# First-group attention normalisation moved into the second group's projection, with new PSUM banks and semaphores for the remaining normalisation

A Trainium2 kernel in raw Bass, reviewed for correctness before it was run.

## The reference

~~~python
import numpy as np
import jax
import jax.numpy as jnp
def _softmax(x, axis=-1):
    return jax.nn.softmax(x, axis=axis)
def _gelu(x):
    return jax.nn.gelu(x, approximate=True)
def _silu(x):
    return jax.nn.silu(x)
def _sigmoid(x):
    return jax.nn.sigmoid(x)
def _layernorm(x, axis=-1, eps=1e-5):
    m = jnp.mean(x, axis=axis, keepdims=True)
    v = jnp.var(x, axis=axis, keepdims=True)
    return (x - m) / jnp.sqrt(v + eps)
def _scatter_add(tgt, idx, src, axis=0):
    return tgt.at[idx].add(src)
def _segment_sum(src, seg, n):
    return jax.ops.segment_sum(src, seg, n)
kernel_name = 'mk_conv_seq_d2_conv_nchw256_17440b'
def setup_inputs(seed: int = 0):
    np.random.seed(seed)
    _w = jnp.asarray
    def _rec_inputs():
        import jax
        import jax.numpy as jnp
        _gk = jax.random.key(seed)
        x = -0.0005207 + 1.001 * jax.random.normal(jax.random.fold_in(_gk, 1), (2, 256, 64, 64), jnp.float32)
        return x
    x = _rec_inputs()
    def _L0_conv_setup():
        import jax, jax.numpy as jnp
        import numpy as np
        B, C, H, W = (2, 256, 64, 64)
        NUM_HEADS = 8
        key = jax.random.key(seed)
        k1, k2, k3 = jax.random.split(key, 3)
        x = jax.random.normal(k1, (B, C, H, W), dtype=jnp.float32)
        w_qkv = jax.random.normal(k2, (3 * C, C), dtype=jnp.float32) * (1.0 / np.sqrt(C))
        w_proj = jax.random.normal(k3, (C, C), dtype=jnp.float32) * (1.0 / np.sqrt(C))
        return {'x': x, 'w_qkv': w_qkv, 'w_proj': w_proj}
    _L0_conv_all = _L0_conv_setup()
    _L0_conv_in = {k: v for k, v in _L0_conv_all.items() if k in ('w_qkv', 'w_proj', )}
    del _L0_conv_all
    def _L1_conv_setup():
        import jax, jax.numpy as jnp
        import numpy as np
        B, C, H, W = (8, 256, 64, 64)
        CM = C // 4
        CI = C - CM
        EPS = 1e-05
        def _conv1x1(t, w, b):
            return jnp.einsum('bchw,oc->bohw', t, w) + b[None, :, None, None]
        def _maxpool2(t):
            b, c, h, w = t.shape
            return t.reshape(b, c, h // 2, 2, w // 2, 2).max(axis=(3, 5))
        key = jax.random.key(seed)
        ks = jax.random.split(key, 12)
        return {'x': jax.random.normal(ks[0], (B, C, H, W), dtype=jnp.float32), 'g_w': jax.random.normal(ks[1], (C, C), dtype=jnp.float32) * 0.05, 'g_b': jax.random.normal(ks[2], (C,), dtype=jnp.float32) * 0.01, 'theta_w': jax.random.normal(ks[3], (CM, CM), dtype=jnp.float32) * 0.1, 'theta_b': jax.random.normal(ks[4], (CM,), dtype=jnp.float32) * 0.01, 'phi_w': jax.random.normal(ks[5], (CM, CI), dtype=jnp.float32) * 0.06, 'phi_b': jax.random.normal(ks[6], (CM,), dtype=jnp.float32) * 0.01, 'W_w': jax.random.normal(ks[7], (C, C), dtype=jnp.float32) * 0.05, 'W_b': jax.random.normal(ks[8], (C,), dtype=jnp.float32) * 0.01, 'bn_gamma': jax.random.normal(ks[9], (C,), dtype=jnp.float32) * 0.1 + 1.0, 'bn_beta': jax.random.normal(ks[10], (C,), dtype=jnp.float32) * 0.01, 'bn_mean': jax.random.normal(ks[11], (C,), dtype=jnp.float32) * 0.1, 'bn_var': jnp.ones((C,), dtype=jnp.float32)}
    _L1_conv_all = _L1_conv_setup()
    _L1_conv_in = {k: v for k, v in _L1_conv_all.items() if k in ('g_w', 'g_b', 'theta_w', 'theta_b', 'phi_w', 'phi_b', 'W_w', 'W_b', 'bn_gamma', 'bn_beta', 'bn_mean', 'bn_var', )}
    del _L1_conv_all
    return {
        "x": x,
        "L0_conv_w_qkv": _L0_conv_in["w_qkv"],
        "L0_conv_w_proj": _L0_conv_in["w_proj"],
        "L1_conv_g_w": _L1_conv_in["g_w"],
        "L1_conv_g_b": _L1_conv_in["g_b"],
        "L1_conv_theta_w": _L1_conv_in["theta_w"],
        "L1_conv_theta_b": _L1_conv_in["theta_b"],
        "L1_conv_phi_w": _L1_conv_in["phi_w"],
        "L1_conv_phi_b": _L1_conv_in["phi_b"],
        "L1_conv_W_w": _L1_conv_in["W_w"],
        "L1_conv_W_b": _L1_conv_in["W_b"],
        "L1_conv_bn_gamma": _L1_conv_in["bn_gamma"],
        "L1_conv_bn_beta": _L1_conv_in["bn_beta"],
        "L1_conv_bn_mean": _L1_conv_in["bn_mean"],
        "L1_conv_bn_var": _L1_conv_in["bn_var"],
    }
def reference(x, L0_conv_w_qkv, L0_conv_w_proj, L1_conv_g_w, L1_conv_g_b, L1_conv_theta_w, L1_conv_theta_b, L1_conv_phi_w, L1_conv_phi_b, L1_conv_W_w, L1_conv_W_b, L1_conv_bn_gamma, L1_conv_bn_beta, L1_conv_bn_mean, L1_conv_bn_var):
    import jax
    import jax.numpy as jnp
    def _L0_conv_ref(x, w_qkv, w_proj):
        import jax, jax.numpy as jnp
        import numpy as np
        B, C, H, W = (2, 256, 64, 64)
        NUM_HEADS = 8
        b, c, h, w = x.shape
        hd = NUM_HEADS
        d = c // hd
        n = h * w
        qkv = jnp.einsum('oc,bchw->bohw', w_qkv, x)
        q, k, v = jnp.split(qkv, 3, axis=1)
        def reshape(t):
            return t.reshape(b, hd, d, n)
        q, k, v = map(reshape, (q, k, v))
        scores = jnp.einsum('bhdi,bhdj->bhij', q, k) / jnp.sqrt(jnp.asarray(d, x.dtype))
        attn = jax.nn.softmax(scores, axis=-1)
        out = jnp.einsum('bhij,bhdj->bhdi', attn, v)
        out = out.reshape(b, c, h, w)
        return jnp.einsum('oc,bchw->bohw', w_proj, out) + x
    def _L1_conv_ref(x, g_w, g_b, theta_w, theta_b, phi_w, phi_b, W_w, W_b, bn_gamma, bn_beta, bn_mean, bn_var):
        import jax, jax.numpy as jnp
        import numpy as np
        B, C, H, W = (8, 256, 64, 64)
        CM = C // 4
        CI = C - CM
        EPS = 1e-05
        def _conv1x1(t, w, b):
            return jnp.einsum('bchw,oc->bohw', t, w) + b[None, :, None, None]
        def _maxpool2(t):
            b, c, h, w = t.shape
            return t.reshape(b, c, h // 2, 2, w // 2, 2).max(axis=(3, 5))
        b, c, h, w = x.shape
        ci = c // 4
        mask_ch = x[:, :ci]
        img_ch = x[:, ci:]
        g_x = _maxpool2(_conv1x1(x, g_w, g_b)).reshape(b, c, -1).transpose(0, 2, 1)
        theta_x = _conv1x1(mask_ch, theta_w, theta_b).reshape(b, ci, -1).transpose(0, 2, 1)
        phi_x = _maxpool2(_conv1x1(img_ch, phi_w, phi_b)).reshape(b, ci, -1)
        f = jnp.einsum('bnc,bcm->bnm', theta_x, phi_x)
        f_div_C = jax.nn.softmax(f, axis=-1)
        y = jnp.einsum('bnm,bmc->bnc', f_div_C, g_x)
        y = y.transpose(0, 2, 1).reshape(b, c, h, w)
        W_y = _conv1x1(y, W_w, W_b)
        inv = jax.lax.rsqrt(bn_var + EPS)
        W_y = (W_y - bn_mean[None, :, None, None]) * (inv * bn_gamma)[None, :, None, None] + bn_beta[None, :, None, None]
        return W_y + x
    def _gn(v, G=32, eps=1e-5):
        B_, C_, H_, W_ = v.shape
        g = v.reshape(B_, G, C_ // G, H_, W_)
        m = jnp.mean(g, axis=(2, 3, 4), keepdims=True)
        s = jnp.var(g, axis=(2, 3, 4), keepdims=True)
        return ((g - m) / jnp.sqrt(s + eps)).reshape(v.shape)
    def _ln_c(v, eps=1e-6):
        m = jnp.mean(v, axis=1, keepdims=True)
        s = jnp.var(v, axis=1, keepdims=True)
        return (v - m) / jnp.sqrt(s + eps)
    def _ln_t(v, eps=1e-5):
        m = jnp.mean(v, axis=-1, keepdims=True)
        s = jnp.var(v, axis=-1, keepdims=True)
        return (v - m) / jnp.sqrt(s + eps)
    def _to_tokens(v):
        B_, C_, H_, W_ = v.shape
        return v.reshape(B_, C_, H_ * W_).transpose(0, 2, 1)
    def _from_tokens(t, like):
        B_, C_, H_, W_ = like.shape
        return t.transpose(0, 2, 1).reshape(B_, C_, H_, W_)
    x = _L0_conv_ref(x, L0_conv_w_qkv, L0_conv_w_proj)
    x = _L1_conv_ref(x, L1_conv_g_w, L1_conv_g_b, L1_conv_theta_w, L1_conv_theta_b, L1_conv_phi_w, L1_conv_phi_b, L1_conv_W_w, L1_conv_W_b, L1_conv_bn_gamma, L1_conv_bn_beta, L1_conv_bn_mean, L1_conv_bn_var)
    return x
_drawn_inputs = setup_inputs
def setup_inputs(seed=0):
    import zlib
    import numpy as np
    out = dict(_drawn_inputs(seed))
    spreads = {'L1_conv_bn_var': (1.0, 0.2)}
    factors = {'L1_conv_g_b': 8.0,
     'L1_conv_theta_b': 8.0,
     'L1_conv_phi_b': 8.0,
     'L1_conv_W_b': 7.242,
     'L1_conv_bn_beta': 6.689}
    for name, (base, spread) in spreads.items():
        noise = np.random.default_rng([zlib.crc32(name.encode()), seed]).standard_normal(out[name].shape)
        drawn = base * np.exp(spread * noise) if base else spread * noise
        out[name] = jnp.asarray(drawn.astype(out[name].dtype))
    for name, factor in factors.items():
        out[name] = (out[name] * factor).astype(out[name].dtype)
    return out
~~~

## The kernel before

This version passed the check below.

Parts that the change does not touch are left out, as marked.

~~~python
from collections import namedtuple
from contextlib import ExitStack
import concourse.bass as bass
from concourse import mybir
ALU = mybir.AluOpType
ACT = mybir.ActivationFunctionType
AX = mybir.AxisListType
F32 = mybir.dt.float32
F16 = mybir.dt.float16
BF16 = mybir.dt.bfloat16
I32 = mybir.dt.int32
B, C, H, W = 2, 256, 64, 64
N = H * W
CT = C // 128
HEADS, D = 8, 32
G = 4
NG = HEADS // G
CH = 512
NC = N // CH
JT = N // 128
CM = C // 4
M = N // 4
MT = M // 128
LP = G * CH // 128
EPS = 1e-5
QS = 16.0
MW = 1024.0
MW1 = 256.0
SCORE1 = 1.0 / (QS * QS)
PS = 1024.0
WS = 256.0
YS = 1.0 / (QS * WS)
LIMIT = 60.0
SCORE = 1.0 / (QS * QS * float(D) ** 0.5)
RING = 8
LAG = 2
SUM_D = [2, 6, 9, 13, 16, 20, 23, 27]
SUM_V = [j for j in range(JT) if j not in SUM_D]
ADDS = len(SUM_V) - 1
PV_FROM = 2
PV_MORE = [8, 14, 20, 26]
def adds_through(j):
    return max(1, sum(1 for t in SUM_V if t <= j) - 1)
def halves_by(i):
    return sum(3 if k in PV_MORE else 2 for k in range(PV_FROM, i + 1))
TERMS = [(0, 0), (0, 1), (1, 0)]
SIDES = [("g", c, k) for c in range(NC) for k in range(CT)] + [("gt", m, 0) for m in range(MT)]
SIDES.insert(16, ("turn", 0, 0))
TURNED = SIDES.index(("turn", 0, 0))
FIRST = 3
SIDES_AT = [[] for _ in range(JT)]
for _s in range(FIRST, len(SIDES)):
    SIDES_AT[(_s - FIRST) * (JT - 1) // (len(SIDES) - FIRST)].append(_s)
assert SUM_V[:2] == [0, 1] and halves_by(JT - 1) == 2 * JT and JT % RING == 0
Part = namedtuple("Part", "tensor tensor_end scalar vector vector_end gpsimd sync sems signals")
KB = 1024
def conv_seq(nc, x, wqkv, wproj, gw, tw, pw, ww, vectors, biases, out, r_dram, r1_dram):
    x_v = x.rearrange("b (t p) n -> b p t n", p=128)
    out_v = out.rearrange("b (t p) n -> b p t n", p=128)
    with ExitStack() as root:
# ... lines 61 to 64 left out
        def sb(ctx, name, shape, dt=F32):
            return ctx.enter_context(nc.sbuf_tensor(unique(name), shape, dt))
        def sem(ctx, name):
            return ctx.enter_context(nc.semaphore(unique(name)))
        scores6 = root.enter_context(nc.psum_tensor("scores6", [128, 6 * CH], F32))
        bank = [scores6[:, i * 3 * CH:(i + 1) * 3 * CH] for i in range(2)]
        psOL = root.enter_context(nc.psum_tensor("psOL", [128, 2 * CH], F32))
        psO, psL = psOL[:, 0:CH], psOL[:, CH:2 * CH]
        def slot(i):
            return scores6[:, (i % 6) * CH:(i % 6 + 1) * CH]
        wq = [sb(root, f"wq_{n}", [128, CT, 3 * C], F16) for n in ("hi", "lo")]
# ... lines 76 to 83 left out
        X = sb(root, "X", [128, CT, N])
        O = sb(root, "O", [128, CT, N])
# ... lines 86 to 88 left out
        L = sb(root, "L", [128, CH])
# ... lines 90 to 97 left out
        RING_AT = 48 * KB
        LATE = 82 * KB
        Q = view(0, (1, 2, N), F16)[:, 0]
        K = view(16 * KB, (1, 2, N), F16)[:, 0]
        V = view(32 * KB, (1, JT, G * D))[:, 0]
        QK = view(0, (2, 2, N), F16)
        Xh = view(RING_AT, (1, CT, N), F16)[:, 0]
        Xl = view(RING_AT + 16 * KB, (1, CT, N), F16)[:, 0]
        sq = [view(80 * KB + 2 * KB * k, (1, 2, CH), BF16)[:, 0] for k in range(2)]
        most = view(84 * KB, (1, 2, CH), BF16)[:, 0]
        top = view(86 * KB, (1, 1, CH), BF16)[:, 0, 0]
        P = view(RING_AT, (1, RING * G, CH))[:, 0]
        acc = view(RING_AT + 64 * KB, (1, G, CH))[:, 0]
        accD = view(RING_AT + 72 * KB, (1, G, CH))[:, 0]
        wq32 = view(RING_AT + 40 * KB, (1, CT, 3 * C))[:, 0]
        cw32 = view(RING_AT + 48 * KB, (1, CT, CM + CM + C))[:, 0]
        tw_sb, pw_sb, gw_sb = cw32[:, 0, 0:CM], cw32[:, :, CM:2 * CM], cw32[:, :, 2 * CM:]
        s_wq = sem(root, "s_wq")
        s_wqs = sem(root, "s_wqs")
        s_w = sem(root, "s_w")
# ... lines 118 to 133 left out
        LOADED = 16 * (len(loads) + len(small))
        SPREAD = 2 + 16 * 2 * G
        once = [s_wq, s_wqs, s_w, s_zero, s_sp, s_id, s_hd, s_cw, s_sq0, s_bn, s_clean, s_past] + s_x
        def load_x(sp, b, c):
            cs = slice(c * CH, (c + 1) * CH)
            sp.dma_start(X[:, :, cs], x_v[b, :, :, cs]).then_inc(s_x[c], 16)
        def end_phase(sems):
            with nc.Block() as block:
                @block.gpsimd
# ... lines 143 to 161 left out
        def sync_setup(sp):
# ... lines 163 to 173 left out
            for r in range(2 * G):
                g, h = divmod(r, G)
                sp.dma_start(spread[32 * g + h:32 * g + h + 1, h * D:(h + 1) * D], ones[0:1, :]).then_inc(s_sp, 16)
        def gpsimd_setup(pool):
            nc.gpsimd.memset(ident[:], 0.0).then_inc(s_id, 1)
# ... lines 179 to 181 left out
        def vector_setup(dve):
            nc.vector.memset(cw32[:, :, 0:CM], 0.0).then_inc(s_zero, 1)
            nc.vector.memset(pw_sb[:, 0, :], 0.0).then_inc(s_zero, 1)
            nc.vector.memset(ones[:], 1.0).then_inc(s_sp, 1)
            nc.vector.memset(spread[:], 0.0).then_inc(s_sp, 1)
            nc.vector.memset(heads[:], 0.0).then_inc(s_hd, 1)
            dve.wait_ge(s_hd, 1)
# ... lines 189 to 192 left out
            nc.vector.scalar_tensor_tensor(out=wq[1][:], in0=wq32, scalar=WS, in1=wq[0][:],
                                           op0=ALU.mult, op1=ALU.subtract).then_inc(s_wqs, 1)
        def scalar_setup(act):
            act.wait_ge(s_wq, 16)
# ... lines 197 to 203 left out
        def vector_weights(dve):
            dve.wait_ge(s_w, LOADED)
            nc.vector.tensor_scalar(sA[:, :, 0], col[:, :, 5], EPS, None, ALU.add).then_inc(s_bn, 1)
            dve.wait_ge(s_bn, 1)
            nc.vector.reciprocal(sA[:, :, 1], sA[:, :, 0]).then_inc(s_bn, 1)
            dve.wait_ge(s_cw, 1)
            nc.vector.scalar_tensor_tensor(out=cw[1][:], in0=cw32, scalar=WS, in1=cw[0][:],
                                           op0=ALU.mult, op1=ALU.subtract).then_inc(s_cw, 1)
        def vector_deviation(dve):
            dve.wait_ge(s_sq0, 1)
            nc.vector.tensor_tensor(sA[:, :, 1], sA[:, :, 0], col[:, :, 2], ALU.mult).then_inc(s_bn, 1)
            nc.vector.tensor_tensor(col[:, :, 6], col[:, :, 1], col[:, :, 4], ALU.subtract).then_inc(s_bn, 1)
            dve.wait_ge(s_bn, 4)
            nc.vector.tensor_tensor(col[:, :, 7], col[:, :, 6], sA[:, :, 1], ALU.mult).then_inc(s_bn, 1)
            dve.wait_ge(s_bn, 5)
            nc.vector.tensor_tensor(sA[:, :, 2], col[:, :, 7], col[:, :, 3], ALU.add).then_inc(s_bn, 1)
            nc.vector.tensor_scalar(sA[:, :, 3], sA[:, :, 1], 1.0 / (PS * QS), None, ALU.mult).then_inc(s_bn, 1)
            dve.wait_ge(s_bn, 7)
        def projection(g):
            s_mm = sem(root, f"s_mm_{g}")
            s_ev = sem(root, f"s_ev_{g}")
            s_hi = sem(root, f"s_hi_{g}")
            s_xh = sem(root, f"s_xh_{g}")
            s_xl = sem(root, f"s_xl_{g}")
            s_sq = sem(root, f"s_sqr_{g}")
            s_nx = sem(root, f"s_nx_{g}")
            s_vm = sem(root, f"s_vm_{g}")
            s_ve = sem(root, f"s_ve_{g}")
            def both_units(c):
                return scores6[:, 3 * c % 6 * CH:(3 * c % 6 + 2) * CH].rearrange("p (k n) -> p k n", n=CH)
            def tensor(pe, between):
                def unit(c, k):
                    w = 3 * c + k
                    if w >= 6:
                        pe.wait_ge(s_ev, c - 1)
                    outs = slice(k * C + g * 128, k * C + (g + 1) * 128)
                    for n, (wp, xp) in enumerate(((0, Xh), (1, Xh), (0, Xl))):
                        if n == 0:
                            pe.wait_ge(s_xh, c + 1)
                        if n == 2:
                            pe.wait_ge(s_xl, c + 1)
                        for t in range(CT):
                            last = nc.tensor.matmul(slot(w), wq[wp][:, t, outs], xp[:, t, c * CH:(c + 1) * CH],
                                                    start=(n == 0 and t == 0), stop=(n == 2 and t == CT - 1))
                    last.then_inc(s_mm, 1)
                def value_unit(c):
                    if c >= 2:
                        pe.wait_ge(s_ve, c - 1)
                    for r in range(4):
                        js = slice((4 * c + r) * 128, (4 * c + r + 1) * 128)
                        for t in range(CT):
                            for n, (xp, wp) in enumerate(((Xh, 0), (Xh, 1), (Xl, 0))):
                                last = nc.tensor.matmul(
                                    slot(3 * c + 2)[:, r * 128:(r + 1) * 128], xp[:, t, js],
                                    wq[wp][:, t, 2 * C + g * 128:2 * C + (g + 1) * 128],
                                    start=(t == 0 and n == 0), stop=(t == CT - 1 and n == 2))
                    last.then_inc(s_vm, 1)
                for c in range(NC):
                    unit(c, 0)
# ... lines 263 to 266 left out
            def scalar(act, loaded, room, q_free):
                def high(c):
                    cs = slice(c * CH, (c + 1) * CH)
                    if loaded:
                        act.wait_ge(s_x[c], loaded)
                    nc.scalar.activation(Xh[:, :, cs], X[:, :, cs], ACT.Copy, scale=QS).then_inc(s_xh, 1)
                if room:
                    room(act)
                high(0)
                for c in range(NC):
                    cs = slice(c * CH, (c + 1) * CH)
                    if c + 1 < NC:
                        high(c + 1)
                    act.wait_ge(s_mm, 2 * c + 2)
                    if c == 0 and q_free:
                        act.wait_ge(*q_free)
                    nc.scalar.activation(QK[:, :, 0, cs], both_units(c), ACT.Copy, scale=1.0 / WS).then_inc(s_hi, 1)
                    if c >= 2:
                        act.wait_ge(s_nx, max(1, c - 2))
                    act.wait_ge(s_hi, c + 1)
                    nc.scalar.activation(sq[c % 2], QK[:, :, 0, cs], ACT.Square).then_inc(s_sq, 1)
                    act.wait_ge(s_vm, c + 1)
                    nc.scalar.activation(V[:, 4 * c:4 * c + 4, :].rearrange("p j n -> p (j n)"), slot(3 * c + 2),
                                         ACT.Copy, scale=1.0 / (QS * WS)).then_inc(s_ve, 1)
            def vector(dve, between):
                def largest(c):
                    dve.wait_ge(s_sq, c + 1)
                    if c >= 2:
                        dve.wait_ge(s_nx, c - 1)
                    nc.vector.tensor_tensor(most, most if c >= 2 else sq[0], sq[c % 2], ALU.max).then_inc(s_nx, 1)
                def low(c):
                    cs = slice(c * CH, (c + 1) * CH)
                    dve.wait_ge(s_xh, c + 1)
                    nc.vector.scalar_tensor_tensor(out=Xl[:, :, cs], in0=X[:, :, cs], scalar=QS, in1=Xh[:, :, cs],
                                                   op0=ALU.mult, op1=ALU.subtract).then_inc(s_xl, 1)
                low(0)
                if between:
                    between(dve)
                for c in range(NC):
                    cs = slice(c * CH, (c + 1) * CH)
                    if c + 1 < NC:
                        low(c + 1)
                    dve.wait_ge(s_hi, c + 1)
                    nc.vector.scalar_tensor_tensor(out=QK[:, :, 1, cs], in0=both_units(c), scalar=1.0 / WS,
                                                   in1=QK[:, :, 0, cs], op0=ALU.mult, op1=ALU.subtract
                                                   ).then_inc(s_ev, 1)
                    if c >= 2:
                        largest(c - 1)
                largest(NC - 1)
                dve.wait_ge(s_nx, NC - 1)
                nc.vector.tensor_tensor(top, most[:, 0, :], most[:, 1, :], ALU.max).then_inc(s_nx, 1)
            sems = [s_mm, s_ev, s_hi, s_xh, s_xl, s_sq, s_nx, s_vm, s_ve]
            signals = dict(ev=s_ev, ve=s_ve, nx=s_nx)
            return Part(tensor, None, scalar, vector, None, None, None, sems, signals)
        def attention(g, ready_for, ahead):
            s_ev, s_ve, s_nx = (ready_for.signals[n] for n in ("ev", "ve", "nx"))
            s_dma = [sem(root, f"s_dma{k}_{g}") for k in range(2)]
            s_ready = sem(root, f"s_ready_{g}")
            s_exp = sem(root, f"s_exp_{g}")
            s_pv = sem(root, f"s_pv_{g}")
            s_add = sem(root, f"s_add_{g}")
            s_sum = sem(root, f"s_sum_{g}")
            s_o_free = sem(root, f"s_o_free_{g}")
# ... lines 330 to 341 left out
            def sums_of_dma(pe, c):
                pe.wait_ge(s_o_free, c + 1)
                for k in range(2):
                    pe.wait_ge(s_dma[k], 16 * len(SUM_D) * (c + 1))
                for h in range(G):
                    last = nc.tensor.matmul(both[h * D:(h + 1) * D, :], ones[:], accD[:, h, :], start=True, stop=False)
                last.then_inc(s_sum, 1)
            def tensor(pe, free):
                def scores(c, j):
# ... lines 351 to 353 left out
                    if c == 0 and j % 4 == 0:
                        pe.wait_ge(s_ev, j // 4 + 1)
                    for n, (kp, qp) in enumerate(TERMS):
                        for h in range(G):
# ... lines 358 to 360 left out
                    last.then_inc(s_ready, 1)
                def values(c, j, lo, hi):
                    if j == 0 and lo == 0 and c:
                        pe.wait_ge(s_l_free, c)
# ... lines 365 to 372 left out
                if free:
                    pe.wait_ge(*free)
                pe.wait_ge(s_ev, NC - 1)
                pe.wait_ge(s_ve, NC - 1)
                scores(0, 0)
                pe.wait_ge(s_ev, NC)
                pe.wait_ge(s_ve, NC)
                for n in range(1, LAG):
                    pe.wait_ge(s_exp, 2 * n - 1)
                    scores(0, n)
                for n in range(NC * JT):
# ... lines 384 to 389 left out
                    if n == 0:
                        pe.wait_ge(s_nx, NC)
                        nc.tensor.matmul(both, heads[:], top, start=True, stop=True).then_inc(s_tr, 1)
                    if n == 1:
                        pe.wait_ge(s_b, 2)
# ... lines 395 to 415 left out
            def slot_free(act, m):
                c, j = divmod(m, JT)
                act.wait_ge(s_pv, m + 1)
                if j in SUM_D:
                    for k in range(2):
                        act.wait_ge(s_dma[k], 16 * (c * len(SUM_D) + SUM_D.index(j) + 1))
                else:
                    act.wait_ge(s_add, c * ADDS + adds_through(j))
            def room(act):
                for m in range(NC * JT - RING, NC * JT - RING + 5):
                    slot_free(act, m)
            def scalar(act):
                for n in range(NC * JT):
                    r = n % RING * G
                    act.wait_ge(s_ready, n + 1)
                    if n >= RING:
                        slot_free(act, n - RING)
                    nc.scalar.activation(P[:, r, :], lead, ACT.Exp, scale=SCORE).then_inc(s_exp, 1)
                    nc.scalar.activation(P[:, r + 1:r + G, :], bank[n % 2].rearrange("p (u n) -> p u n", n=CH),
                                         ACT.Exp, scale=SCORE).then_inc(s_exp, 1)
            def output_out(dve, c):
                dve.wait_ge(s_pv, (c + 1) * JT)
                nc.vector.tensor_copy(O[:, g, c * CH:(c + 1) * CH], both).then_inc(s_o_free, 1)
            def sums_out(dve, c):
                dve.wait_ge(s_sum, (c + 1) * 2)
                if c:
                    dve.wait_ge(s_out, 16 * c)
                elif ahead:
                    dve.wait_ge(ahead.signals["out"], 16 * NC)
                nc.vector.tensor_copy(L[:], both).then_inc(s_l_free, 1)
            def vector(dve, at, room):
                dve.wait_ge(s_tr, 1)
                nc.vector.tensor_reduce(bound[:, 0:1], both, AX.X, ALU.max).then_inc(s_b, 1)
                dve.wait_ge(s_b, 1)
                nc.vector.tensor_tensor(bound[:, 2:3], bound[:, 0:1], bound[:, 0:1], ALU.mult).then_inc(s_b, 1)
                dve.wait_ge(s_tr, 2)
                nc.vector.tensor_reduce(worst[:, at:at + 1], both[0:1, 0:128], AX.X, ALU.max).then_inc(s_b, 1)
                if room:
                    dve.wait_ge(*room)
                for c in range(NC):
                    if c:
                        sums_out(dve, c - 1)
                    for n in range(ADDS):
# ... lines 459 to 470 left out
                        if n == ADDS // 2 and c:
                            dve.wait_ge(s_out, 16 * c)
                            nc.vector.reciprocal(Ls[:, g, c - 1:c, :], Ls[:, g, c - 1:c, :]).then_inc(s_inv, 1)
            def vector_end(dve):
                sums_out(dve, NC - 1)
            def gpsimd(pool, clean):
                for c in range(NC):
# ... lines 478 to 480 left out
                    for i, j in enumerate(SUM_D):
                        for k in range(2):
# ... lines 483 to 486 left out
                            if i == 0:
                                if c:
                                    pool.wait_ge(s_sum, c * 2 - 1)
                                elif ahead:
                                    pool.wait_ge(ahead.signals["sum"], NC * 2 - 1)
                                nc.gpsimd.dma_start(dst, src).then_inc(s_dma[k], 16)
                            else:
                                pool.wait_ge(s_dma[k], 16 * (c * len(SUM_D) + i))
                                nc.gpsimd.dma_start(dst, src, accum_op=ALU.add).then_inc(s_dma[k], 16)
                for k in range(2):
                    pool.wait_ge(s_dma[k], 16 * NC * len(SUM_D))
                pool.dma_reset(range(s_dma[0].num, s_dma[1].num + 1))
            def sync(sp, b, following=None):
                for c in range(NC):
                    if c == NC - 1:
# ... lines 502 to 514 left out
        def second_layer(behind, homes):
# ... lines 516 to 535 left out
            TA = view(LATE, (1, 1, N), F16)[:, 0, 0]
            TB = view(LATE + 8 * KB, (1, 1, N), F16)[:, 0, 0]
            PA = view(LATE + 16 * KB, (1, 1, M), F16)[:, 0, 0]
            PB = view(LATE + 18 * KB, (1, 1, M), F16)[:, 0, 0]
# ... lines 540 to 584 left out
            ROWS = [0, 1, NC - 1, NC]
            q = CH // 4
            SZ = [3, 3, 2]
            NE = len(SZ)
            HALF = JT // 2
            def rows_of(c):
                return 0 if c < ROWS[1] else 1 if c < ROWS[2] else 2
            def two_banks(i):
                k = (i + 1) % 3
                return scores6[:, k * 2 * CH:(k + 1) * 2 * CH]
            def spread_to(c):
                return psOL if c else scores6[:, 4 * CH:6 * CH]
            def side_bank(s):
                return (psO, psL)[s % 2]
            def gpsimd(pool, b, clean):
                if b is not None:
                    pool.wait_ge(behind.signals["sum"], NC * 2)
                nc.gpsimd.memset(TB[CM:128, :].bitcast(F32), 0.0).then_inc(s_pad, 1)
                nc.gpsimd.memset(PB[CM:128, :].bitcast(F32), 0.0).then_inc(s_pad, 1)
                pool.wait_ge(s_pad, 2)
                nc.gpsimd.memset(PB[CM:CM + 1, :], MW1).then_inc(s_pad, 1)
# ... lines 606 to 611 left out
                if clean:
                    pool.wait_ge(s_e0, JT)
                    pool.wait_ge(s_r1, 32)
                    pool.wait_ge(s_row, 32)
                    pool.wait_ge(s_s, 1)
                    pool.wait_ge(s_t, 2)
                    clean(pool)
            def tensor(pe, b, between):
                def broadcast(c):
                    pe.wait_ge(s_rc[rows_of(c)], 16 * NG)
                    if c:
                        pe.wait_ge(s_norm, c)
                    if c == 1 and between:
                        pe.wait_ge(behind.signals["l_free"], NC)
                    for g in range(NG):
                        rows = slice(32 * g, 32 * g + G)
                        last = nc.tensor.matmul(spread_to(c)[:, g * CH:(g + 1) * CH], spread[rows, :],
                                                Rr[rows, c * CH:(c + 1) * CH], start=True, stop=True)
                    last.then_inc(s_bc, 1)
                def project(c, t):
                    u = CT * c + t
                    pe.wait_ge(s_norm, c + 1)
                    if u >= 4:
                        pe.wait_ge(s_ev, u - 3)
                    for k in range(CT):
                        last = nc.tensor.matmul(slot(u % 4), wp_sb[:, k, t * 128:(t + 1) * 128],
                                                O[:, k, c * CH:(c + 1) * CH], start=(k == 0), stop=(k == CT - 1))
                    last.then_inc(s_mm, 1)
                def theta_phi(c):
                    pe.wait_ge(s_yl, CT * c + CT)
# ... lines 642 to 649 left out
                def side(s):
# ... lines 651 to 653 left out
                    else:
                        pe.wait_ge(s_norm, NC)
                    if kind == "g":
                        outs = slice(2 * CM + 128 * k, 2 * CM + 128 * (k + 1))
# ... lines 658 to 674 left out
                if between:
                    pe.wait_ge(behind.signals["exp"], 2 * NC * JT)
                broadcast(0)
                if between:
# ... lines 679 to 694 left out
                for i in range(JT):
                    for s in SIDES_AT[i]:
                        side(s)
                    if i == 0:
                        pe.wait_ge(s_ev, CT * NC)
                        pe.wait_ge(s_lo, NC - 1)
                    if i == 1:
# ... lines 702 to 761 left out
            def scalar(act, b):
# ... lines 763 to 773 left out
                def theta_high(c):
                    act.wait_ge(s_th, c + 1)
                    for rows in (TA, TB):
                        nc.scalar.activation(rows[0:CM, c * CH:(c + 1) * CH], th[:, c % 2, :], ACT.Copy,
                                             scale=QS).then_inc(s_hi, 1)
                def phi_high(k):
                    ks = slice(k * M // 2, (k + 1) * M // 2)
                    act.wait_ge(s_ph, (k + 1) * NC // 2)
                    for rows in (slice(0, CM), slice(CM, 128)):
                        nc.scalar.activation(PA[rows, ks], ph[:, ks], ACT.Copy, scale=QS).then_inc(s_pa, 1)
                if b == 0:
                    scalar_deviation(act)
# ... lines 786 to 832 left out
            def results(dve, c):
                ns = bass.ds(c * CH, CH)
                for t in range(CT):
                    dve.wait_ge(s_y, c * 2 + t + 5)
                    nc.vector.scalar_tensor_tensor(
                        out=z[:, t, :], in0=psOL[:, t * CH:(t + 1) * CH], scalar=sA[:, t, 3:4],
                        in1=R1[:, ns], op0=ALU.mult, op1=ALU.mult).then_inc(s_yf, 1)
                    dve.wait_ge(s_yf, c * 2 + t + 3)
                    dve.wait_ge(s_st, c * 32 + 16 * (t + 1))
                    nc.vector.scalar_tensor_tensor(
                        out=res[:, t, :], in0=z[:, t, :], scalar=sA[:, t, 2:3],
                        in1=X[:, t, ns], op0=ALU.add, op1=ALU.add).then_inc(s_res, 1)
            def vector(dve, b, between):
                def normalise(c):
                    cs = slice(c * CH, (c + 1) * CH)
                    dve.wait_ge(s_bc, c + 1)
                    nc.vector.tensor_tensor(O[:, :, cs], O[:, :, cs],
                                            spread_to(c).rearrange("p (g n) -> p g n", n=CH), ALU.mult
                                            ).then_inc(s_norm, 1)
                def residual(u):
                    c, t = divmod(u, CT)
                    cs = slice(c * CH, (c + 1) * CH)
                    dve.wait_ge(s_mm, u + 1)
                    nc.vector.tensor_tensor(X[:, t, cs], X[:, t, cs], slot(u % 4), ALU.add).then_inc(s_ev, 1)
                def low(u):
                    c, t = divmod(u, CT)
                    cs = slice(c * CH, (c + 1) * CH)
# ... lines 860 to 867 left out
                def phi_pool(c):
                    dve.wait_ge(s_tp, c + 1)
                    largest(keys[:, c % 2, :], slot(4 + c % 2)[CM:128, :]).then_inc(s_pool, 1)
                def phi(c):
                    dve.wait_ge(s_pool, c + 1)
                    nc.vector.tensor_scalar(ph[:, c * q:(c + 1) * q], keys[:, c % 2, :], YS, tb_sb[:, 1:2],
                                            ALU.mult, ALU.add).then_inc(s_ph, 1)
                def phi_low(k):
                    ks = slice(k * M // 2, (k + 1) * M // 2)
                    dve.wait_ge(s_pa, 2 * k + 1)
                    nc.vector.scalar_tensor_tensor(out=PB[0:CM, ks], in0=ph[:, ks], scalar=QS, in1=PA[0:CM, ks],
                                                   op0=ALU.mult, op1=ALU.subtract).then_inc(s_pb, 1)
                def theta_low(c):
                    cs = slice(c * CH, (c + 1) * CH)
                    dve.wait_ge(s_hi, 2 * c + 1)
                    nc.vector.scalar_tensor_tensor(out=TA[CM:128, cs], in0=th[:, c % 2, :], scalar=QS,
                                                   in1=TA[0:CM, cs], op0=ALU.mult, op1=ALU.subtract
# ... lines 885 to 899 left out
                def values_of(s):
                    kind, x, k = SIDES[s]
                    if kind == "g":
                        dve.wait_ge(s_free, s + 1)
                        nc.vector.tensor_scalar(Gp[:, k, x * q:(x + 1) * q], pooled[:, s % 2, :], YS,
                                                col[:, k, 0:1], ALU.mult, ALU.add).then_inc(s_gp, 1)
                dve.sem_inc(s_l, 2 * NE)
                dve.sem_inc(s_y, 4)
# ... lines 908 to 912 left out
                for c in range(NC + 1):
                    if c == 1:
                        for n in range(NG):
                            dve.wait_ge(homes[n], 16 * NC if b is not None else 16)
                        nc.vector.reciprocal(Ls[:, :, NC - 1, :], Ls[:, :, NC - 1, :]).then_inc(s_rec, 1)
                    if c >= 2:
# ... lines 919 to 954 left out
                dve.wait_ge(s_tr, 1)
                nc.vector.tensor_copy(m16T[:, 1, :], psL[0:HALF, 0:128]).then_inc(s_t, 1)
                dve.wait_ge(s_tr, 2)
                nc.vector.tensor_copy(sumT[:], psO[0:JT, 0:128]).then_inc(s_t, 1)
                def lows(c, p):
                    for k in range(NE):
                        ms = slice(3 * k, 3 * k + SZ[k])
                        dve.wait_ge(s_h, c * NE + k + 1)
                        nc.vector.scalar_tensor_tensor(
                            out=Pl[:, p, ms, :], in0=P32[:, p, ms, :], scalar=PS, in1=Ph[:, p, ms, :],
                            op0=ALU.mult, op1=ALU.subtract).then_inc(s_l, 1)
                if b == 0:
                    vector_deviation(dve)
# ... lines 968 to 971 left out
                with dve.Fori(0, NC // 2 - 1) as i:
                    lows(2 * i + 2, 0)
                    results(dve, 2 * i + 1)
                    lows(2 * i + 3, 1)
                    results(dve, 2 * i + 2)
            def vector_end(dve):
                results(dve, NC - 1)
            def sync(sp, b, dram, following):
                def rows(k):
                    cs = slice(ROWS[k] * CH, ROWS[k + 1] * CH)
                    for g in range(NG):
                        sp.dma_start(Rr[32 * g:32 * g + G, cs], r_dram[dram, g * G:(g + 1) * G, cs]).then_inc(s_rc[k], 16)
                sp.wait_ge(s_rec, 1)
                for g in range(NG):
                    sp.dma_start(r_dram[dram, g * G:(g + 1) * G, N - CH:N], Ls[:, g, NC - 1, :]).then_inc(s_back, 16)
                sp.wait_ge(s_back, 16 * NG)
                rows(2)
                sp.dma_start(ww_sb, ww.rearrange("(t p) o -> p t o", p=128)).then_inc(s_ww, 16)
                sp.wait_ge(s_ww, 16)
                sp.wait_ge(s_free, TURNED + 1)
# ... lines 992 to 1000 left out
                    for t in range(CT):
                        sp.wait_ge(s_res, c * 2 + t + 1)
                        sp.dma_start(out_v[dram, :, t, c * CH:(c + 1) * CH], res[:, t, :]).then_inc(s_st, 16)
                    if following is not None:
                        load_x(sp, following, c)
                sp.wait_ge(s_st, 16 * (CT * NC + 1))
            def rows_ahead(sp, dram):
                for k in range(2):
                    cs = slice(ROWS[k] * CH, ROWS[k + 1] * CH)
                    for g in range(NG):
                        sp.dma_start(Rr[32 * g:32 * g + G, cs], r_dram[dram, g * G:(g + 1) * G, cs]).then_inc(s_rc[k], 16)
            sems = [s_ww, s_back, s_rec, s_bc, s_norm, s_mm, s_ev, s_yh, s_yl, s_pad, s_tp, s_th, s_hi, s_lo, s_pool, s_ph,
                    s_pa, s_pb, s_side, s_free, s_gp, s_gh, s_s0, s_mx, s_m16, s_mb, s_e0, s_n, s_tr, s_t, s_row, s_r1,
                    s_s, s_e, s_h, s_l, s_y, s_yf, s_res, s_st] + s_rc
            signals = dict(rows=rows_ahead, yf=s_yf, st=s_st)
            return Part(tensor, None, scalar, vector, vector_end, gpsimd, sync, sems, signals)
        project = [projection(g) for g in range(NG)]
        attend = []
        for g in range(NG):
# ... lines 1020 to 1030 left out
        CLEAN = 2
        with nc.Block() as block:
# ... lines 1033 to 1049 left out
            def _(act):
                scalar_setup(act)
                for b in range(B):
                    if b:
                        act.wait_ge(s_clean, CLEAN * b - 1)
                        act.sem_inc(s_past, 1)
                    project[0].scalar(act, 16 * (b + 1), None, (layer1.signals["yf"], CT * NC + 2) if b else None)
                    if b == 0:
                        scalar_weights(act)
                    attend[0].scalar(act)
                    project[1].scalar(act, None, attend[0].signals["room"], None)
                    attend[1].scalar(act)
                    if b:
                        act.wait_ge(s_clean, CLEAN * b)
                        act.sem_inc(s_past, 1)
                    layer1.scalar(act, b)
            @block.vector
            def _(dve):
                vector_setup(dve)
                for b in range(B):
                    if b:
                        dve.wait_ge(s_clean, CLEAN * b - 1)
                        dve.sem_inc(s_past, 1)
                    project[0].vector(dve, layer1.vector_end if b else None)
                    if b == 0:
                        vector_weights(dve)
                    attend[0].vector(dve, NG * b, (layer1.signals["st"], 16 * (CT * NC + 1)) if b else None)
                    project[1].vector(dve, attend[0].vector_end)
                    attend[1].vector(dve, NG * b + 1, None)
                    if b:
                        dve.wait_ge(s_clean, CLEAN * b)
                        dve.sem_inc(s_past, 1)
                    layer1.vector(dve, b, attend[1].vector_end)
                layer1.vector_end(dve)
                nc.vector.tensor_reduce(worst[:, B * NG:B * NG + 1], worst[:, 0:B * NG], AX.X, ALU.max).then_inc(s_bn, 1)
                dve.wait_ge(s_bn, 8)
                nc.vector.tensor_scalar(safe[:], worst[:, B * NG:B * NG + 1], (LIMIT / SCORE) ** 2, None, ALU.is_le
# ... lines 1087 to 1094 left out
                    layer1.gpsimd(pool, b, clean_first if b + 1 < B else None)
            @block.sync
            def _(sp):
                sync_setup(sp)
                for b in range(B):
                    if b:
                        sp.wait_ge(s_clean, CLEAN * b - 1)
                        sp.sem_inc(s_past, 1)
                    attend[0].sync(sp, b)
                    if b:
                        sp.wait_ge(s_clean, CLEAN * b)
                        sp.sem_inc(s_past, 1)
                    attend[1].sync(sp, b, lambda sp: layer1.signals["rows"](sp, b))
                    layer1.sync(sp, b, b, b + 1 if b + 1 < B else None)
        end_phase(once + first_sems + layer1.sems)
        def general(b):
            with ExitStack():
                for g in range(NG):
                    with nc.Block() as block:
# ... lines 1114 to 1128 left out
                    with ExitStack() as c2:
# ... lines 1130 to 1145 left out
                        for h in range(G):
                            rows = slice(h * D, (h + 1) * D)
                            with nc.Block() as block:
# ... lines 1149 to 1168 left out
                                def _(pe):
# ... lines 1170 to 1179 left out
                                    pe.wait_ge(s_t, 1)
                                    nc.tensor.transpose(psL[0:JT, 0:128], mcol[:, :], ident[:, :]).then_inc(s_t, 1)
                                @block.scalar
                                def _(act):
# ... lines 1184 to 1262 left out
def kernel(**inputs):
# ... lines 1264 to 1275 left out
    for name, a in zip(("x", "w_qkv", "w_proj", "g_w", "theta_w", "phi_w", "W_w", "vectors", "biases"), laid_out):
        a = _np.ascontiguousarray(a)
        arrays[f"in_{name}"] = a
        args.append(nc.dram_tensor(f"in_{name}", a.shape, _mybir.dt.from_np(a.dtype), kind="ExternalInput").ap())
    args.append(nc.dram_tensor("out", (B, C, N), _mybir.dt.float32, kind="ExternalOutput").ap())
    args.append(nc.dram_tensor("att_inv", (B, HEADS, N), _mybir.dt.float32, kind="Internal").ap())
    args.append(nc.dram_tensor("pool_inv", (B, 1, N), _mybir.dt.float32, kind="Internal").ap())
# ... lines 1283 to 1286 left out
~~~

## The change

The reciprocal softmax sums of head group 0 are known for chunks 0 to 6 before the second group's projection begins. The change broadcasts them from DRAM into an SBUF buffer `Rf`, laid over idle ring space, and lets VectorE scale group 0's output between the projection's own steps. The second layer then has to spread and multiply group 1 only, except in the last chunk. Its spreads can alternate between `psO` and `psL` instead of holding both banks.

~~~diff
--- before.py
+++ after.py
@@ -42,8 +42,10 @@
 def adds_through(j):
     return max(1, sum(1 for t in SUM_V if t <= j) - 1)
 def halves_by(i):
     return sum(3 if k in PV_MORE else 2 for k in range(PV_FROM, i + 1))
+SUMS = 2
+FIRST_ROWS = [(0, 3), (3, NC - 1)]
 TERMS = [(0, 0), (0, 1), (1, 0)]
 SIDES = [("g", c, k) for c in range(NC) for k in range(CT)] + [("gt", m, 0) for m in range(MT)]
 SIDES.insert(16, ("turn", 0, 0))
 TURNED = SIDES.index(("turn", 0, 0))
@@ -104,8 +106,9 @@
         Xh = view(RING_AT, (1, CT, N), F16)[:, 0]
         Xl = view(RING_AT + 16 * KB, (1, CT, N), F16)[:, 0]
         sq = [view(80 * KB + 2 * KB * k, (1, 2, CH), BF16)[:, 0] for k in range(2)]
         most = view(84 * KB, (1, 2, CH), BF16)[:, 0]
+        Rf = view(88 * KB, (1, 1, (NC - 1) * CH))[:, 0, 0]
         top = view(86 * KB, (1, 1, CH), BF16)[:, 0, 0]
         P = view(RING_AT, (1, RING * G, CH))[:, 0]
         acc = view(RING_AT + 64 * KB, (1, G, CH))[:, 0]
         accD = view(RING_AT + 72 * KB, (1, G, CH))[:, 0]
@@ -228,8 +231,10 @@
             s_sq = sem(root, f"s_sqr_{g}")
             s_nx = sem(root, f"s_nx_{g}")
             s_vm = sem(root, f"s_vm_{g}")
             s_ve = sem(root, f"s_ve_{g}")
+            s_rf = [sem(root, f"s_rf{k}_{g}") for k in range(len(FIRST_ROWS))]
+            s_nf = sem(root, f"s_nf_{g}")
             def both_units(c):
                 return scores6[:, 3 * c % 6 * CH:(3 * c % 6 + 2) * CH].rearrange("p (k n) -> p k n", n=CH)
             def tensor(pe, between):
                 def unit(c, k):
@@ -287,9 +292,19 @@
                     nc.scalar.activation(sq[c % 2], QK[:, :, 0, cs], ACT.Square).then_inc(s_sq, 1)
                     act.wait_ge(s_vm, c + 1)
                     nc.scalar.activation(V[:, 4 * c:4 * c + 4, :].rearrange("p j n -> p (j n)"), slot(3 * c + 2),
                                          ACT.Copy, scale=1.0 / (QS * WS)).then_inc(s_ve, 1)
-            def vector(dve, between):
+            def spread_first(sp, b):
+                sp.wait_ge(attend[0].signals["sum"], SUMS * NC)
+                for k, (lo, hi) in enumerate(FIRST_ROWS):
+                    cs = slice(lo * CH, hi * CH)
+                    sp.dma_start(Rf[:, cs], r_dram[b, 0:G, cs].unsqueeze(1).broadcast_to([G, D, (hi - lo) * CH])
+                                 ).then_inc(s_rf[k], 16)
+            def normalise_first(dve, c):
+                cs = slice(c * CH, (c + 1) * CH)
+                dve.wait_ge(s_rf[sum(1 for lo, hi in FIRST_ROWS if hi <= c)], 16)
+                nc.vector.tensor_tensor(O[:, 0, cs], O[:, 0, cs], Rf[:, cs], ALU.mult).then_inc(s_nf, 1)
+            def vector(dve, between, first=False):
                 def largest(c):
                     dve.wait_ge(s_sq, c + 1)
                     if c >= 2:
                         dve.wait_ge(s_nx, c - 1)
@@ -311,14 +326,16 @@
                                                    in1=QK[:, :, 0, cs], op0=ALU.mult, op1=ALU.subtract
                                                    ).then_inc(s_ev, 1)
                     if c >= 2:
                         largest(c - 1)
+                    if c and first:
+                        normalise_first(dve, c - 1)
                 largest(NC - 1)
                 dve.wait_ge(s_nx, NC - 1)
                 nc.vector.tensor_tensor(top, most[:, 0, :], most[:, 1, :], ALU.max).then_inc(s_nx, 1)
-            sems = [s_mm, s_ev, s_hi, s_xh, s_xl, s_sq, s_nx, s_vm, s_ve]
-            signals = dict(ev=s_ev, ve=s_ve, nx=s_nx)
-            return Part(tensor, None, scalar, vector, None, None, None, sems, signals)
+            sems = [s_mm, s_ev, s_hi, s_xh, s_xl, s_sq, s_nx, s_vm, s_ve, s_nf] + s_rf
+            signals = dict(ev=s_ev, ve=s_ve, nx=s_nx, nf=s_nf)
+            return Part(tensor, None, scalar, vector, None, None, spread_first, sems, signals)
         def attention(g, ready_for, ahead):
             s_ev, s_ve, s_nx = (ready_for.signals[n] for n in ("ev", "ve", "nx"))
             s_dma = [sem(root, f"s_dma{k}_{g}") for k in range(2)]
             s_ready = sem(root, f"s_ready_{g}")
@@ -423,12 +440,14 @@
                     act.wait_ge(s_add, c * ADDS + adds_through(j))
             def room(act):
                 for m in range(NC * JT - RING, NC * JT - RING + 5):
                     slot_free(act, m)
-            def scalar(act):
+            def scalar(act, emptied):
                 for n in range(NC * JT):
                     r = n % RING * G
                     act.wait_ge(s_ready, n + 1)
+                    if n == 5 and emptied:
+                        act.wait_ge(*emptied)
                     if n >= RING:
                         slot_free(act, n - RING)
                     nc.scalar.activation(P[:, r, :], lead, ACT.Exp, scale=SCORE).then_inc(s_exp, 1)
                     nc.scalar.activation(P[:, r + 1:r + G, :], bank[n % 2].rearrange("p (u n) -> p u n", n=CH),
@@ -591,10 +610,12 @@
                 return 0 if c < ROWS[1] else 1 if c < ROWS[2] else 2
             def two_banks(i):
                 k = (i + 1) % 3
                 return scores6[:, k * 2 * CH:(k + 1) * 2 * CH]
+            def groups_of(c):
+                return range(NG) if c == NC - 1 else [1]
             def spread_to(c):
-                return psOL if c else scores6[:, 4 * CH:6 * CH]
+                return slot(5) if c == 0 else psOL if c == NC - 1 else (psO, psL)[c % 2]
             def side_bank(s):
                 return (psO, psL)[s % 2]
             def gpsimd(pool, b, clean):
                 if b is not None:
@@ -617,16 +638,18 @@
                     pool.wait_ge(s_t, 2)
                     clean(pool)
             def tensor(pe, b, between):
                 def broadcast(c):
-                    pe.wait_ge(s_rc[rows_of(c)], 16 * NG)
-                    if c:
+                    pe.wait_ge(s_rc[rows_of(c)], 16 * len(groups_of(c)))
+                    if c == NC - 1:
                         pe.wait_ge(s_norm, c)
+                    elif c >= 3:
+                        pe.wait_ge(s_norm, c - 1)
                     if c == 1 and between:
                         pe.wait_ge(behind.signals["l_free"], NC)
-                    for g in range(NG):
+                    for n, g in enumerate(groups_of(c)):
                         rows = slice(32 * g, 32 * g + G)
-                        last = nc.tensor.matmul(spread_to(c)[:, g * CH:(g + 1) * CH], spread[rows, :],
+                        last = nc.tensor.matmul(spread_to(c)[:, n * CH:(n + 1) * CH], spread[rows, :],
                                                 Rr[rows, c * CH:(c + 1) * CH], start=True, stop=True)
                     last.then_inc(s_bc, 1)
                 def project(c, t):
                     u = CT * c + t
@@ -845,10 +868,10 @@
             def vector(dve, b, between):
                 def normalise(c):
                     cs = slice(c * CH, (c + 1) * CH)
                     dve.wait_ge(s_bc, c + 1)
-                    nc.vector.tensor_tensor(O[:, :, cs], O[:, :, cs],
-                                            spread_to(c).rearrange("p (g n) -> p g n", n=CH), ALU.mult
+                    part = O[:, NG - len(groups_of(c)):NG, cs]
+                    nc.vector.tensor_tensor(part, part, spread_to(c).rearrange("p (g n) -> p g n", n=CH), ALU.mult
                                             ).then_inc(s_norm, 1)
                 def residual(u):
                     c, t = divmod(u, CT)
                     cs = slice(c * CH, (c + 1) * CH)
@@ -978,9 +1001,9 @@
                 results(dve, NC - 1)
             def sync(sp, b, dram, following):
                 def rows(k):
                     cs = slice(ROWS[k] * CH, ROWS[k + 1] * CH)
-                    for g in range(NG):
+                    for g in groups_of(ROWS[k]):
                         sp.dma_start(Rr[32 * g:32 * g + G, cs], r_dram[dram, g * G:(g + 1) * G, cs]).then_inc(s_rc[k], 16)
                 sp.wait_ge(s_rec, 1)
                 for g in range(NG):
                     sp.dma_start(r_dram[dram, g * G:(g + 1) * G, N - CH:N], Ls[:, g, NC - 1, :]).then_inc(s_back, 16)
@@ -1006,9 +1029,9 @@
                 sp.wait_ge(s_st, 16 * (CT * NC + 1))
             def rows_ahead(sp, dram):
                 for k in range(2):
                     cs = slice(ROWS[k] * CH, ROWS[k + 1] * CH)
-                    for g in range(NG):
+                    for g in groups_of(ROWS[k]):
                         sp.dma_start(Rr[32 * g:32 * g + G, cs], r_dram[dram, g * G:(g + 1) * G, cs]).then_inc(s_rc[k], 16)
             sems = [s_ww, s_back, s_rec, s_bc, s_norm, s_mm, s_ev, s_yh, s_yl, s_pad, s_tp, s_th, s_hi, s_lo, s_pool, s_ph,
                     s_pa, s_pb, s_side, s_free, s_gp, s_gh, s_s0, s_mx, s_m16, s_mb, s_e0, s_n, s_tr, s_t, s_row, s_r1,
                     s_s, s_e, s_h, s_l, s_y, s_yf, s_res, s_st] + s_rc
@@ -1055,11 +1078,11 @@
                         act.sem_inc(s_past, 1)
                     project[0].scalar(act, 16 * (b + 1), None, (layer1.signals["yf"], CT * NC + 2) if b else None)
                     if b == 0:
                         scalar_weights(act)
-                    attend[0].scalar(act)
+                    attend[0].scalar(act, None)
                     project[1].scalar(act, None, attend[0].signals["room"], None)
-                    attend[1].scalar(act)
+                    attend[1].scalar(act, (project[1].signals["nf"], NC - 1))
                     if b:
                         act.wait_ge(s_clean, CLEAN * b)
                         act.sem_inc(s_past, 1)
                     layer1.scalar(act, b)
@@ -1073,9 +1096,9 @@
                     project[0].vector(dve, layer1.vector_end if b else None)
                     if b == 0:
                         vector_weights(dve)
                     attend[0].vector(dve, NG * b, (layer1.signals["st"], 16 * (CT * NC + 1)) if b else None)
-                    project[1].vector(dve, attend[0].vector_end)
+                    project[1].vector(dve, attend[0].vector_end, True)
                     attend[1].vector(dve, NG * b + 1, None)
                     if b:
                         dve.wait_ge(s_clean, CLEAN * b)
                         dve.sem_inc(s_past, 1)
@@ -1100,8 +1123,9 @@
                     if b:
                         sp.wait_ge(s_clean, CLEAN * b - 1)
                         sp.sem_inc(s_past, 1)
                     attend[0].sync(sp, b)
+                    project[1].sync(sp, b)
                     if b:
                         sp.wait_ge(s_clean, CLEAN * b)
                         sp.sem_inc(s_past, 1)
                     attend[1].sync(sp, b, lambda sp: layer1.signals["rows"](sp, b))
~~~

## The check

The check is the build for the chip, then a run in the instruction-level simulator with its race detector on. The run must end, and the outputs must be finite and agree with the reference within bounds. The ways it can end:

A. it passes
B. a data race: two accesses to the same memory (SBUF, PSUM or DRAM) that nothing orders, a PSUM bank conflict among them
C. a semaphore race: a wait that different increments can meet, or an increment or clear that is not ordered with a wait and can change what the wait sees
D. deadlock or hang: instructions wait on each other for ever, whether the build finds the cycle, the simulator stops, or the run times out
E. NaN or inf turns up in an output or on the way
F. wrong values: finite, but they differ from the reference by more than the check allows
G. a read of memory that was never written or still holds another tile's data, or an access out of bounds
H. the build refuses the kernel: no space, an operand or instruction that the hardware rules do not allow, or a check of the builder such as low-precision accumulation
I. the chip stops the program with an error

## The review, before the run

**`Rf` against the probability ring.** `Rf` is 7·512·4 B = 14 KB at 88 KB, so it covers 88–102 KB. Ring slots are 8 KB from 48 KB, so it overlaps slots 5 and 6 only. `sq`, `most` and `top` end at or below 88 KB.
- Before the write, SP waits `attend[0].signals["sum"]` for 2·8 = 16. The last PE sum follows every PV matmul, and `sums_of_dma` waits for all accumulate DMAs. The acc sum must follow the DVE adds. All slot readers are therefore covered.
- After the reads, ACT waits for `nf` ≥ 7 at `n == 5`, before the first write to slot 5. Slot 6 follows in program order. Slot 4 ends at 88 KB, so `n == 4` needs no wait.
- `TB`, `PA` and `PB` reuse these bytes only after `attend[1]`'s sums, which descend from those exps.

**Counts.**
- `normalise_first(c - 1)` runs for c = 1..7, giving seven `s_nf` increments against a wait of 7.
- Each `s_rf[k]` receives one DMA of 16. Chunks 0–2 select index 0 and chunks 3–6 select index 1, so both are waited on.
- `s_rc[0]` and `s_rc[1]` now get one DMA each against a wait of 16. `s_rc[2]` gets two against 32.
- `s_norm` still receives one increment per chunk, so the waits for `NC` still hold.
- The new semaphores are in the Part's `sems`, so they should be cleared between batches with the others. All their waits precede later work that the pool's clean waits on.

**`O` in place.** `output_out` wrote these chunks on DVE. Its `s_o_free` reaches PE, then `s_sum`, and DVE waits for that in `attend[0].vector_end` before the loop. The scaled values reach PE through `s_nf` → ACT → `s_exp`. Layer 1 rescales only `O[:, 1:2, cs]` for chunks 0–6 and both groups for chunk 7. No chunk is scaled twice or missed on this path.

**PSUM.**
- Chunk 0 uses `slot(5)`, free after the full `exp` wait.
- Chunk 1 uses `psL` after `l_free`, and chunk 2 uses `psO`, also free by then.
- Chunks 3–6 wait `s_norm` ≥ c−1, which means `normalise(c-2)`, the bank's last reader, is done.
- Chunk 7 takes both banks after seven normalisations. `side` waits for `s_norm` = `NC`.
- Shapes agree: [128,1,512] for one group and [128,2,512] for two.

**Deadlock.** DVE runs `between` before any `s_rf` wait, so `s_l_free` reaches `NC` and SP can leave `attend[0].sync`. Its sum wait adds no new dependence on DVE or Pool. ACT's wait at `n == 5` depends only on project[1], which DVE finishes before `attend[1].vector`.

**Layout.** The source is [4, 32, n] with a zero step, and the destination is [128, n]. Partition 32h+d receives head h, which matches `both[h*D:(h+1)*D, :]`. Keeping the destination's partitions in dim 0 obeys the rule on the Trainium skill's page "DMA: Bandwidth & Descriptors". The shapes differ while the element counts agree, so some risk remains in the builder.

**Least trusted place.** `spread_first` has no wait of its own on the DRAM store of the reciprocals; a sum semaphore does not prove that store landed. The order must come from inside `attend[0].sync`, whose `if c == NC - 1` body is not shown. The old `rows_ahead` read the same group 0 rows and passed, so a completion wait existed somewhere on its path. The natural place is right after the store, in group 0's own sync. If it stood only before `following`, this would be a DRAM race.

**Fallback.** `general` is untouched. If it relies on `normalise` for group 0, chunks 0–6 would stay unscaled there. These inputs should stay under `LIMIT`: the loose norm bound gives scores near 35–40 against 60. That path should not run.

Chances: A 75%, B 9%, C 3%, D 3%, E 1%, F 3%, G 1%, H 4%, I 1%.

Forecast: A

## The result

The version passed the check. It also gave the right result on a Trainium2 chip.

## An earlier try

An earlier version of this change failed with a semaphore race:

~~~text
SemaphoreRace: DVE (I-29452) waits for semaphore $140 s_rf_1 >= 16, which can be met by SP (I-34376) (incremented it to 16) and also by SP (I-34377) (incremented it to 32): on hardware the wait may pass after either.
~~~

From that version to this one:

~~~diff
--- before.py
+++ after.py
@@ -226,19 +226,19 @@
             s_mm = sem(root, f"s_mm_{g}")
             s_ev = sem(root, f"s_ev_{g}")
             s_hi = sem(root, f"s_hi_{g}")
             s_xh = sem(root, f"s_xh_{g}")
             s_xl = sem(root, f"s_xl_{g}")
             s_sq = sem(root, f"s_sqr_{g}")
             s_nx = sem(root, f"s_nx_{g}")
             s_vm = sem(root, f"s_vm_{g}")
             s_ve = sem(root, f"s_ve_{g}")
-            s_rf = sem(root, f"s_rf_{g}")
+            s_rf = [sem(root, f"s_rf{k}_{g}") for k in range(len(FIRST_ROWS))]
             s_nf = sem(root, f"s_nf_{g}")
             def both_units(c):
                 return scores6[:, 3 * c % 6 * CH:(3 * c % 6 + 2) * CH].rearrange("p (k n) -> p k n", n=CH)
             def tensor(pe, between):
                 def unit(c, k):
                     w = 3 * c + k
                     if w >= 6:
                         pe.wait_ge(s_ev, c - 1)
                     outs = slice(k * C + g * 128, k * C + (g + 1) * 128)
@@ -289,25 +289,25 @@
                     if c >= 2:
                         act.wait_ge(s_nx, max(1, c - 2))
                     act.wait_ge(s_hi, c + 1)
                     nc.scalar.activation(sq[c % 2], QK[:, :, 0, cs], ACT.Square).then_inc(s_sq, 1)
                     act.wait_ge(s_vm, c + 1)
                     nc.scalar.activation(V[:, 4 * c:4 * c + 4, :].rearrange("p j n -> p (j n)"), slot(3 * c + 2),
                                          ACT.Copy, scale=1.0 / (QS * WS)).then_inc(s_ve, 1)
             def spread_first(sp, b):
                 sp.wait_ge(attend[0].signals["sum"], SUMS * NC)
-                for lo, hi in FIRST_ROWS:
+                for k, (lo, hi) in enumerate(FIRST_ROWS):
                     cs = slice(lo * CH, hi * CH)
                     sp.dma_start(Rf[:, cs], r_dram[b, 0:G, cs].unsqueeze(1).broadcast_to([G, D, (hi - lo) * CH])
-                                 ).then_inc(s_rf, 16)
+                                 ).then_inc(s_rf[k], 16)
             def normalise_first(dve, c):
                 cs = slice(c * CH, (c + 1) * CH)
-                dve.wait_ge(s_rf, 16 * (1 + sum(1 for lo, hi in FIRST_ROWS if hi <= c)))
+                dve.wait_ge(s_rf[sum(1 for lo, hi in FIRST_ROWS if hi <= c)], 16)
                 nc.vector.tensor_tensor(O[:, 0, cs], O[:, 0, cs], Rf[:, cs], ALU.mult).then_inc(s_nf, 1)
             def vector(dve, between, first=False):
                 def largest(c):
                     dve.wait_ge(s_sq, c + 1)
                     if c >= 2:
                         dve.wait_ge(s_nx, c - 1)
                     nc.vector.tensor_tensor(most, most if c >= 2 else sq[0], sq[c % 2], ALU.max).then_inc(s_nx, 1)
                 def low(c):
                     cs = slice(c * CH, (c + 1) * CH)
@@ -326,19 +326,19 @@
                                                    in1=QK[:, :, 0, cs], op0=ALU.mult, op1=ALU.subtract
                                                    ).then_inc(s_ev, 1)
                     if c >= 2:
                         largest(c - 1)
                     if c and first:
                         normalise_first(dve, c - 1)
                 largest(NC - 1)
                 dve.wait_ge(s_nx, NC - 1)
                 nc.vector.tensor_tensor(top, most[:, 0, :], most[:, 1, :], ALU.max).then_inc(s_nx, 1)
-            sems = [s_mm, s_ev, s_hi, s_xh, s_xl, s_sq, s_nx, s_vm, s_ve, s_rf, s_nf]
+            sems = [s_mm, s_ev, s_hi, s_xh, s_xl, s_sq, s_nx, s_vm, s_ve, s_nf] + s_rf
             signals = dict(ev=s_ev, ve=s_ve, nx=s_nx, nf=s_nf)
             return Part(tensor, None, scalar, vector, None, None, spread_first, sems, signals)
         def attention(g, ready_for, ahead):
             s_ev, s_ve, s_nx = (ready_for.signals[n] for n in ("ev", "ve", "nx"))
             s_dma = [sem(root, f"s_dma{k}_{g}") for k in range(2)]
             s_ready = sem(root, f"s_ready_{g}")
             s_exp = sem(root, f"s_exp_{g}")
             s_pv = sem(root, f"s_pv_{g}")
             s_add = sem(root, f"s_add_{g}")
~~~

## Why

**The arrival of `Rf`: the earlier try decides this place.** `spread_first` issues two DMAs back to back, for chunks 0–2 and 3–6 (`FIRST_ROWS = [(0, 3), (3, NC - 1)]`).
- In the earlier version both added 16 to one `s_rf`. The wait was `16 * (1 + sum(1 for lo, hi in FIRST_ROWS if hi <= c))`, which is 16 for chunks 0–2 and 32 for chunks 3–6.
- The detector refused a wait for 16 that "can be met by SP (I-34376)" and "also by SP (I-34377)". Nothing made the second DMA wait for the first.
- Now `s_rf[k]` has one producer in each batch, and every wait asks for its whole 16.
- `s_rc[2]` still takes two DMAs, but `broadcast` waits for their total: 16·2 = 32.

The Trainium skill's page "DMA: Bandwidth & Descriptors" says why the shared count is unsafe. An HWDGE transfer on k engines writes 16 − k at once. If the source's outer dimension of 4 sets k = 4, two DMAs give 24 before any data lands. That figure is an inference, not run.

**`Rf` over the ring.** `Rf` is 7·512·4 B = 14 KB at 88 KB. Ring slots are 8 KB from 48 KB, so it covers slot 5 and most of slot 6.
- `room` frees only slots 0–4, so the write needs more; before it SP waits `sp.wait_ge(attend[0].signals["sum"], SUMS * NC)`, which is 16.
- The next overwrite is held by `if n == 5 and emptied: act.wait_ge(*emptied)`, with the count `NC - 1` = 7.
- `normalise_first(dve, c - 1)` runs for c = 1 to 7, so it gives exactly seven increments.
- This wait orders exp's write of slot 5 directly after VectorE's reads of `Rf`. Whether the chain through `pe.wait_ge(s_nx, NC)`, whose last increment VectorE gives after those reads in its program, would order them without it is not settled. A count of 8 would never be met. Neither was run.
- The setup staging `wq32` (88–94 KB) and `cw32` (96–99 KB) share these bytes. Their readers come before `attend[0]` in the ACT and DVE programs, so its sums follow them.

**PSUM.** For chunks 1–6, `spread_to` alternates `(psO, psL)[c % 2]`. The last reader of chunk c's bank is `normalise(c - 2)`, and `pe.wait_ge(s_norm, c - 1)` waits for it from c = 3. Chunk 1 waits for `l_free`, and chunk 2 follows it on PE. Chunk 7 takes both banks after `s_norm` ≥ 7. Waiting for c − 2 would not itself cover that read; other PE waits in the lines left out may cover it, and this was not run.

**Each chunk is scaled once.** Group 0's chunks 0–6 are scaled in `normalise_first`. `part = O[:, NG - len(groups_of(c)):NG, cs]` is `O[:, 1:2]` for those chunks and `O[:, 0:2]` for chunk 7. The `[G, D, n]` broadcast puts head h on partitions 32h to 32h+31, as the value sums do.

**Second batch.** `s_rf` and `s_nf` are in `sems`. Left uncleared, their old counts would meet the second batch's waits at once (not run). The run covers B = 2 and passed.

**No cycle.** On DVE, `between(dve)` comes before the loop with the `s_rf` waits. On SP, `spread_first` comes after `attend[0].sync`. On ACT, the wait at `n == 5` comes after all of `project[1].scalar`. DVE gives the seven increments before `attend[1].vector`.

**Not settled.** The line that makes SP wait for group 0's reciprocal stores is among the lines left out; the clean race report and the right values indicate such an order. The `general` path is unchanged while `normalise` now skips most of group 0. Nothing shown says whether that path ran, or whether it would still be right.

## On a chip

A simulator pass is not a run on the chip. By the Trainium skill's DMA page a semaphore fills in parts, but here each of the two broadcasts in flight together has its own `s_rf[k]`, and every wait asks for its whole 16. The result says this version also gave the right result on a Trainium2 chip. That is good evidence, but nothing shown says how many runs it covers or whether the `general` path ran.

## The review in hindsight

The forecast was right. The step that decided the place where the earlier try failed was "Each `s_rf[k]` receives one DMA of 16. Chunks 0–2 select index 0 and chunks 3–6 select index 1, so both are waited on." The slot arithmetic for `Rf`, the seven `s_nf` increments and the bank reuse at c − 1 were also worked out with numbers and hold.

There are two real flaws. The review gave the count for `s_rf[k]` but did not say why two semaphores are used: one shared count would have matched the totals too, and it raced. The claim that "the loose norm bound gives scores near 35–40 against 60" has no working behind it, so "That path should not run" stays unproven. The review also did not mention that `wq32` and `cw32` share bytes with `Rf`; the two `view` lines show it, and the order is safe. Its list of second-layer tensors in these bytes leaves out `TA`, at 82–90 KB.

Naming the unseen DRAM store wait as the least trusted place was fair, since the order there rests on lines left out.

## What to carry to other kernels

When two DMAs can be in flight together and a consumer waits for the first alone, give each its own semaphore; with both in flight on one semaphore, a wait below the full sum does not say which of them has landed. When a buffer is laid over idle ring space, turn its byte range into slot numbers, find the wait that empties those slots and the wait before the first overwrite, and count the increments behind each. When work moves from one phase to another, check that every chunk is still handled exactly once on each path that uses the old code.
